# A change to a kernel

A Trainium2 kernel in raw Bass. Each change is traced through the code before it is run; then its result is given, and at the end why.

## The inputs

The reference program's inputs, by name, type and shape:

~~~text
r_bottom_output: float32 [2048, 128]
ids: int32 [2048, 26]
tbl_0: float32 [1250, 128]
tbl_1: float32 [1250, 128]
tbl_2: float32 [125000, 128]
tbl_3: float32 [12500, 128]
tbl_4: float32 [12500, 128]
tbl_5: float32 [12500, 128]
tbl_6: float32 [1000, 128]
tbl_7: float32 [12500, 128]
tbl_8: float32 [1250, 128]
tbl_9: float32 [12500, 128]
tbl_10: float32 [1000, 128]
tbl_11: float32 [12500, 128]
tbl_12: float32 [1000, 128]
tbl_13: float32 [12500, 128]
tbl_14: float32 [1000, 128]
tbl_15: float32 [1250, 128]
tbl_16: float32 [1000, 128]
tbl_17: float32 [1000, 128]
tbl_18: float32 [1000, 128]
tbl_19: float32 [1000, 128]
tbl_20: float32 [1250, 128]
tbl_21: float32 [1250, 128]
tbl_22: float32 [1000, 128]
tbl_23: float32 [12500, 128]
tbl_24: float32 [1250, 128]
tbl_25: float32 [1250, 128]
W_top1: float32 [479, 512]
b_top1: float32 [512]
W_top2: float32 [512, 256]
b_top2: float32 [256]
W_top3: float32 [256, 1]
~~~

## The kernel

This version passes the check below. Lines that stand in the diff are not repeated here, as marked.

~~~python
from contextlib import ExitStack
import concourse.bass as bass
from concourse import mybir
LOOKED_UP = 8
def choose_tables(rows):
    small = sorted(sorted(range(len(rows)), key=lambda t: (rows[t], t))[:LOOKED_UP])
    return [t for t in range(len(rows)) if t not in small], small
def pack_groups(places):
    wanted = {7: 24, 5: 18}
    groups, start = [], 0
    for k in range(places // 3):
        height = min(wanted.get(k, 3 * k + 2), places - 1)
        groups.append((start, height, [j for j in range(3 * k, 3 * k + 3) if j > 0]))
        start += height
    return groups
def pair_order(places, features):
    def row(i, j):
        a, b = sorted((features[i], features[j]))
        return a * places - a * (a + 1) // 2 + b - a - 1
    order = []
    for _, _, cols in pack_groups(places):
        for i in range(cols[-1]):
            order += [row(i, j) for j in cols if j > i]
    return order
def dlrm_tower(nc, bottom, ids, id_rows, tables, small_tables, w1, w1_bottom, b1, w2, b2, w3, y_out):
    f32, f32r, i32 = mybir.dt.float32, mybir.dt.float32r, mybir.dt.int32
    ACT = mybir.ActivationFunctionType
    ALU = mybir.AluOpType
    BATCH, D = bottom.shape
    P = 128
    TILE = P
    HALVES = 2
    UNIT = TILE * HALVES
    UNITS = BATCH // UNIT
    SLOTS = 2 * HALVES
    H1, H2 = w1.shape[1], w2.shape[1]
    N1, N2 = H1 // P, H2 // P
    GATHERED, K = len(tables), len(small_tables)
    E = GATHERED + 1
    PLACES = E + K
    FB = 4
    TURNS = -(-E // FB)
    EVAC = HALVES * TURNS + K
    J = PLACES - 1
    ROWS = small_tables[0].shape[0]
    RCH = 8
    RP = ROWS // RCH
    assert RP * RCH == ROWS and RP <= P and all(t.shape[0] == ROWS for t in small_tables)
    HOT = 4
    PIECES = K * RCH // HOT
    RING = 3
    assert RCH == 2 * HOT
    Q = 4
    QP = P // Q
    XB = 16
    BANKS = UNIT // Q // XB
    QX = UNIT // Q
    GROUPS = pack_groups(PLACES)
    PACK = 3
# ... lines 60 to 65 stand in the diff
            return ctx.enter_context(nc.sbuf_tensor(name, shape, dt))
        def pb(name, shape):
            return ctx.enter_context(nc.psum_tensor(name, shape, f32))
        def sem(name):
            return ctx.enter_context(nc.semaphore(name))
        emb = [sb(f"emb{s}", [P, E, D], f32) for s in range(SLOTS)]
        idx = [sb(f"idx{s}", [P, GATHERED], i32) for s in range(SLOTS)]
        xt = sb("xt", [P, UNIT, PLACES], f32)
        tab_hi = sb("tab_hi", [RP, K, RCH * D], f32r)
        tab_lo = sb("tab_lo", [RP, K, RCH * D], f32r)
        id_bc = sb("id_bc", [P, K, UNIT], i32)
        hot = sb("hot", [RP, RING, HOT, UNIT], f32r)
        row_i = sb("row_i", [P, RCH], i32)
        gram_hl = sb("gram_hl", [P, J, 2, QX], f32r)
        pairs = sb("pairs", [P, PACK, Q, 2, QX], f32r)
        bot_hi = sb("bot_hi", [P, UNIT], f32r)
        bot_lo = sb("bot_lo", [P, UNIT], f32r)
        w1_hi = sb("w1_hi", [P, CHUNKS, H1], f32r)
        w1_lo = sb("w1_lo", [P, CHUNKS, H1], f32r)
        w2_hi = sb("w2_hi", [P, N1, H2], f32r)
        w2_lo = sb("w2_lo", [P, N1, H2], f32r)
# ... lines 87 to 97 stand in the diff
            assert (at + width) * 4 <= tensor[:, :, :].free_nbytes()
            return flat[:, at:at + width]
        w1_stage = stage(emb[3], 0, PACK * H1)
        bottom_stage = stage(emb[3], PACK * H1, H1)
        w2_stage = stage(emb[2], 0, N1 * H2)
# ... lines 103 to 109 stand in the diff
        gathered = [[sem(f"gathered{s}_{g}") for g in range(TURNS)] for s in range(SLOTS)]
        idx_in = [sem(f"idx_in{s}") for s in range(SLOTS)]
        bottom_in = [sem(f"bottom_in{s}") for s in range(SLOTS)]
        stage_zero = sem("stage_zero")
        tab_in = [sem(f"tab_in{t}") for t in range(K)]
        w1_in = sem("w1_in")
        w2_in = sem("w2_in")
        small_in = sem("small_in")
        tab_hi_done = sem("tab_hi_done")
        tab_split = sem("tab_split")
        w_hi_done = sem("w_hi_done")
        w_split = sem("w_split")
        pad_zero = sem("pad_zero")
        ident_zero = sem("ident_zero")
        ident_ready = sem("ident_ready")
        rows_made = sem("rows_made")
        rows_ready = sem("rows_ready")
        tile_begun = sem("tile_begun")
        ids_in = sem("ids_in")
        hot_ready = sem("hot_ready")
        hot_first_used = sem("hot_first_used")
        turned_ready = sem("turned_ready")
        looked_up = sem("looked_up")
        xt_ready = sem("xt_ready")
        bot_hi_ready = sem("bot_hi_ready")
        bot_lo_ready = sem("bot_lo_ready")
        gram_ready = sem("gram_ready")
        gram_hi_ready = sem("gram_hi_ready")
        gram_lo_ready = sem("gram_lo_ready")
        packed = sem("packed")
        packed_by_pool = sem("packed_by_pool")
        layer1_done = sem("layer1_done")
        h1_hi_ready = sem("h1_hi_ready")
        h1_f_ready = sem("h1_f_ready")
        h1_lo_ready = sem("h1_lo_ready")
        layer2_done = sem("layer2_done")
        h2_ready = sem("h2_ready")
# ... lines 147 to 152 stand in the diff
        def first(u):
            return isinstance(u, int) and u == 0
        def last_unit(u):
# ... lines 156 to 170 stand in the diff
            with engine.Fori(0, pairs_of_units) as v:
                step(v * 2 + 1, 1)
# ... lines 173 to 182 stand in the diff
                to = pairs[start:start + height, PACK - len(cols):PACK, q, :, :]
# ... lines 184 to 197 stand in the diff
                sp.dma_start(tab_stage[t], small_tables[t].rearrange("(p c) d -> p (c d)", c=RCH))\
                  .then_inc(tab_in[t], 16)
            sp.dma_start(w2_stage.rearrange("p (k n) -> p k n", k=N1),
                         w2.rearrange("(k p) n -> p k n", p=P)).then_inc(w2_in, 16)
            sp.dma_start(bottom_stage, w1_bottom).then_inc(w1_in, 16)
            sp.dma_start(b1_sb[:, :], b1).then_inc(small_in, 16)
            sp.dma_start(b2_sb[:, :], b2).then_inc(small_in, 16)
            sp.dma_start(w3_sb[:, :], w3).then_inc(small_in, 16)
            sp.wait_ge(tab_split, 1)
            load_tile(1, 1)
            sp.wait_ge(stage_zero, 1)
            at = 0
            for start, _, cols in GROUPS:
                c0 = PACK - len(cols)
                whole, width = cols[0], len(cols)
                sp.dma_start(w1_stage[start:start + whole, c0 * H1:PACK * H1],
                             w1[at:at + whole * width, :].rearrange("(i c) n -> i (c n)", c=width))\
                  .then_inc(w1_in, 16)
                at += whole * width
                for i in range(cols[0], cols[-1]):
                    n = cols[-1] - i
                    sp.dma_start(w1_stage[start + i:start + i + 1, (PACK - n) * H1:PACK * H1],
                                 w1[at:at + n, :].rearrange("(a c) n -> a (c n)", a=1)).then_inc(w1_in, 16)
                    at += n
            sp.wait_ge(tab_split, K)
            sp.wait_ge(w_split, 1)
            load_tile(2, 2)
            sp.wait_ge(w_split, 2)
            load_tile(3, 3)
            def step(u, par):
                more = not isinstance(u, int) or u + 2 < UNITS
                if more:
                    sp.wait_ge(turned_ready, u * HALVES * TURNS + TURNS)
                    load_tile((u + 2) * HALVES, par * HALVES)
# ... lines 232 to 248 stand in the diff
            pool.wait_ge(ident_zero, 1)
            pool.affine_select(out=ident[:, :], in_=ident[:, :], compare_op=ALU.not_equal, fill=1.0,
                               base=0, pattern=[[-1, P]], channel_multiplier=1).then_inc(ident_ready, 1)
            pool.iota(row_i[:, :], pattern=[[1, RCH]], base=0, channel_multiplier=RCH).then_inc(rows_made, 1)
            with pool.Fori(0, UNITS // 2) as v:
                for s in range(SLOTS):
                    pool.wait_ge(idx_in[s], (v + 1) * 16)
                    pool.sem_inc(tile_begun, 1)
                    for g in range(TURNS):
                        for e in places_of(g):
                            if e == 0:
                                continue
                            pool.indirect_dma_start(
# ... lines 262 to 269 stand in the diff
                act.wait_ge(tab_in[t], 16)
                nc.scalar.activation(tab_hi[:, t, :], tab_stage[t], ACT.Copy).then_inc(tab_hi_done, 1)
            act.wait_ge(w2_in, 16)
            nc.scalar.activation(w2_hi[:, :, :].rearrange("p k n -> p (k n)"), w2_stage,
                                 ACT.Copy).then_inc(w_hi_done, 1)
            def w1_high():
                act.wait_ge(w1_in, (1 + sum(len(cols) for _, _, cols in GROUPS)) * 16)
                nc.scalar.activation(w1_hi[:, 0:PACK, :].rearrange("p c n -> p (c n)"), w1_stage,
# ... lines 278 to 355 stand in the diff
        def _(dve):
            nc.vector.memset(w1_stage, 0.0).then_inc(stage_zero, 1)
            nc.vector.memset(pairs[:, :, :, :, :].rearrange("p c q l x -> p (c q l x)").bitcast(f32), 0.0).then_inc(pad_zero, 1)
            nc.vector.memset(grams[:, 0, :], 0.0).then_inc(pad_zero, 1)
            nc.vector.memset(grams[:, 1, :], 0.0).then_inc(pad_zero, 1)
            dve.wait_ge(rows_made, 1)
            nc.vector.tensor_copy(row_of[:, 0:RCH], row_i[:, :]).then_inc(rows_ready, 1)
            dve.wait_ge(rows_ready, 1)
            def one_hot(u, n):
                t, c = n * HOT // RCH, n * HOT % RCH
                before, unit = n - RING, u
                if before < 0:
                    before, unit = max(m for m in range(PIECES) if m % RING == n % RING), u - 1
                if not first(u) or before == n - RING:
                    used = looked_up if before % 2 else hot_first_used
                    dve.wait_ge(used, unit * K + before // 2 + 1)
                nc.vector.tensor_tensor(
                    hot[:, n % RING, :, :],
                    id_bc[0:RP, t, :].unsqueeze(1).broadcast_to([RP, HOT, UNIT]),
                    row_of[0:RP, c:c + HOT].unsqueeze(2).broadcast_to([RP, HOT, UNIT]),
                    ALU.is_equal).then_inc(hot_ready, 1)
            dve.wait_ge(ids_in, 16)
            for n in range(RING):
                one_hot(0, n)
            for t in range(K):
                dve.wait_ge(tab_hi_done, t + 1)
                nc.vector.tensor_tensor(tab_lo[:, t, :], tab_stage[t], tab_hi[:, t, :].bitcast(f32),
# ... lines 383 to 394 stand in the diff
                    w1_lo[:, 0:PACK, :].rearrange("p c n -> p (c n)"), w1_stage,
                    w1_hi[:, 0:PACK, :].rearrange("p c n -> p (c n)").bitcast(f32), ALU.subtract)
# ... lines 397 to 442 stand in the diff
            pe.wait_ge(pad_zero, 3)
            def turn(u, par, n, h, g):
                s = par * HALVES + h
                if g == 0:
                    pe.wait_ge(bottom_in[s], (u - par) * 8 + 16)
# ... lines 448 to 458 stand in the diff
                    piece = (t * RCH + c) // HOT
                    if c % HOT == 0:
                        pe.wait_ge(hot_ready, u * PIECES + piece + 1)
                    for tab in (tab_hi, tab_lo):
                        last = nc.tensor.matmul(
                            out, tab[:, t, c * D:(c + 1) * D],
                            hot[:, piece % RING, c % HOT, :],
                            start=(c == 0 and tab is tab_hi), stop=(c == RCH - 1 and tab is tab_lo))
                    if c % HOT == HOT - 1 and c < RCH - 1:
                        last.then_inc(hot_first_used, 1)
                last.then_inc(looked_up, 1)
            def three_passes(out, terms):
                n = 0
                for whi, wlo, xhi, xlo in terms:
                    for w, x in ((whi, xhi), (wlo, xhi), (whi, xlo)):
# ... lines 474 to 490 stand in the diff
                terms.append((w1_hi[:, PACK, cols], w1_lo[:, PACK, cols], bot_hi[:, :], bot_lo[:, :]))
                three_passes(layer[:, n % 2, 0:UNIT], terms).then_inc(layer1_done, 1)
            def layer2(u):
                pe.wait_ge(h1_lo_ready, (u + 1) * N1)
                for m in range(N2):
                    cols = slice(m * P, (m + 1) * P)
                    terms = [(w2_hi[:, k, cols], w2_lo[:, k, cols], h1_hi[:, k, :], h1_lo[:, k, :])
                             for k in range(N1)]
                    three_passes(layer[:, m % 2, 0:UNIT], terms).then_inc(layer2_done, 1)
            def layer3(u):
                pe.wait_ge(h2_ready, (u + 1) * N2)
                for m in range(N2):
# ... lines 503 to 552 stand in the diff
def kernel(**inputs):
    import numpy as np
    import concourse.bacc as bacc
    from concourse.bass_utils import run_bass_kernel_spmd
    nc = bacc.Bacc("TRN2", target_bir_lowering=False, num_devices=1)
    arrays = {}
    def give(name, a):
        a = np.ascontiguousarray(a)
        arrays[name] = a
        return nc.dram_tensor(name, a.shape, mybir.dt.from_np(a.dtype), kind="ExternalInput").ap()
    def columns(a):
        return np.asarray(a).reshape(-1, 128).T
    large, small = choose_tables([inputs[f"tbl_{t}"].shape[0] for t in range(TABLES)])
    features = [0] + [t + 1 for t in large + small]
    places = len(features)
    order = pair_order(places, features)
    ids, w1 = np.asarray(inputs["ids"]), np.asarray(inputs["W_top1"])
    bottom = give("bottom", inputs["r_bottom_output"])
    y = nc.dram_tensor("y", (bottom.shape[0], 1), mybir.dt.float32, kind="ExternalOutput").ap()
    dlrm_tower(
        nc, bottom,
        give("ids_large", ids[:, large]),
        give("ids_small", ids[:, small].T),
        [give(f"tbl_{t}", inputs[f"tbl_{t}"]) for t in large],
        [give(f"tbl_{t}", inputs[f"tbl_{t}"]) for t in small],
        give("w1_pairs", w1[order]),
        give("w1_bottom", w1[len(order):]),
        give("b_top1", columns(inputs["b_top1"])),
        give("w_top2", inputs["W_top2"]),
        give("b_top2", columns(inputs["b_top2"])),
        give("w_top3", columns(inputs["W_top3"])),
        y)
    r = run_bass_kernel_spmd(nc, [arrays], core_ids=[0])
    return r.results[0]["y"]
~~~

## The check

Each version is built for the chip and then run in the instruction-level simulator with its race detector on. The run must end, and the outputs must be finite and agree with the reference within bounds. A version can fail by a data race, a semaphore race, a deadlock, NaN or inf, wrong values, a read of memory that it has not written, or a refusal by the build. The simulator fills memory that was never written with NaN and refuses most reads of bytes that still belong to an earlier tile.

## Change 1, to the kernel above

~~~diff
--- before.py
+++ after.py
@@ -60,6 +60,8 @@
     CHUNKS = PACK + 1
     assert sum(h for _, h, _ in GROUPS) == P
     PACKS = Q * len(GROUPS)
+    TURNED = 3
+    assert EVAC % TURNED == 0
     ctx = ExitStack()
     with ctx:
         def sb(name, shape, dt):
@@ -87,11 +89,11 @@
         w3_sb = sb("w3_sb", [P, N2], f32)
         b1_sb = sb("b1_sb", [P, N1], f32)
         b2_sb = sb("b2_sb", [P, N2], f32)
-        h1_f = sb("h1_f", [P, UNIT], f32)
+        h1_f = sb("h1_f", [P, 2, UNIT], f32)
         h1_hi = sb("h1_hi", [P, N1, UNIT], f32r)
         h1_lo = sb("h1_lo", [P, N1, UNIT], f32r)
         h2_sb = sb("h2_sb", [P, N2, UNIT], f32)
-        y_sb = sb("y_sb", [1, UNIT], f32)
+        y_sb = h2_sb[0:1, 0, :]
         ident = sb("ident", [P, P], f32)
         def stage(tensor, at, width):
             flat = tensor[:, :, :].rearrange("p a b -> p (a b)")
@@ -103,7 +105,7 @@
         spots = ([stage(emb[1], 0, RCH * D), stage(emb[2], N1 * H2, RCH * D)]
                  + [stage(xt, n * RCH * D, RCH * D) for n in range(K - 2)])
         tab_stage = [spot[0:RP, :] for spot in spots]
-        turned = pb("turned", [P, 2, FB * P])
+        turned = pb("turned", [P, TURNED, FB * P])
         grams = pb("grams", [P, 2, 512])
         layer = pb("layer", [P, 2, 512])
         row_of = pb("row_of", [P, 512])
@@ -147,6 +149,7 @@
         layer3_done = sem("layer3_done")
         y_ready = sem("y_ready")
         y_stored = sem("y_stored")
+        y_free = sem("y_free")
         block = ctx.enter_context(nc.Block())
         def places_of(g):
             return range(g * FB, min((g + 1) * FB, E))
@@ -156,15 +159,14 @@
             return isinstance(u, int) and u == UNITS - 1
         LOOKS = [("look", None, t) for t in range(K)]
         TURN0, TURN1 = ([("turn", h, g) for g in range(TURNS)] for h in range(HALVES))
-        def early(u):
-            if first(u):
-                return LOOKS + TURN0
-            mixed = []
-            for n in range(max(TURNS, K)):
-                mixed += LOOKS[n:n + 1] + TURN0[n:n + 1]
-            return mixed
-        LATE = [TURN1[0:2], TURN1[2:4], TURN1[4:]]
-        EARLY = K + TURNS
+        ITEMS = []
+        for n in range(K):
+            ITEMS.append(LOOKS[n])
+            if n < TURNS:
+                ITEMS.append(TURN0[n])
+            else:
+                ITEMS += TURN1[2 * (n - TURNS):2 * (n - TURNS) + 2]
+        EARLY = [item for item in ITEMS if item not in TURN1]
         def over_units(engine, step, apart=1):
             pairs_of_units = (UNITS - 1 - apart) // 2
             step(0, 0)
@@ -173,10 +175,15 @@
                 step(v * 2 + 2, 0)
             for u in range(1 + 2 * pairs_of_units, UNITS):
                 step(u, u % 2)
-        def gram_bank(bank):
-            src = grams[:, bank % 2, 0:XB * J].rearrange("p (x j) -> p j x", j=J)
-            at = bank * XB
-            return src, [gram_hl[:, :, part, at:at + XB] for part in range(2)]
+        def fills_of(u):
+            if not last_unit(u):
+                return [(range(Q), n * XB) for n in range(BANKS)]
+            return [(tiles, n * XB) for tiles in (range(0, Q // 2), range(Q // 2, Q)) for n in range(BANKS)]
+        def gram_fill(u, n):
+            tiles, at = fills_of(u)[n]
+            rows = slice(tiles[0] * QP, (tiles[-1] + 1) * QP)
+            src = grams[rows, n % 2, 0:XB * J].rearrange("p (x j) -> p j x", j=J)
+            return src, [gram_hl[rows, :, part, at:at + XB] for part in range(2)]
         def send_packs(engine, numbers, done):
             for number in numbers:
                 (start, height, cols), q = GROUPS[number // Q], number % Q
@@ -184,14 +191,19 @@
                 of = gram_hl[q * QP:q * QP + height, cols[0] - 1:cols[-1], :, :]
                 engine.dma_start(to.rearrange("p c l x -> p c (l x)").bitcast(f32),
                                  of.rearrange("p j l x -> p j (l x)").bitcast(f32)).then_inc(done, 16)
-        turn_of = "sync scalar gpsimd sync scalar sync gpsimd scalar sync gpsimd scalar sync gpsimd sync scalar sync gpsimd scalar"
-        LAST_PACKS = {name: [n for n in reversed(range(PACKS)) if turn_of.split()[n % 18] == name]
-                      for name in ("sync", "scalar", "gpsimd")}
+        ACT_PACKS = range(1, PACKS, 4)
+        SP_PACKS = [n for n in range(PACKS) if n not in ACT_PACKS]
+        FIRST_PACKS, SECOND_PACKS = ([n for n in range(PACKS) if n % Q in tiles]
+                                     for tiles in ((0, 1), (2, 3)))
+        SHARE = "sync scalar gpsimd sync scalar sync gpsimd scalar sync".split() * 2
+        SECOND = {name: [n for n, by in zip(SECOND_PACKS, SHARE) if by == name]
+                  for name in ("sync", "scalar", "gpsimd")}
         @block.sync
         def _(sp):
             def load_tile(t, s):
                 sp.dma_start(idx[s][:, :], ids[bass.ds(t * TILE, TILE), :]).then_inc(idx_in[s], 16)
                 sp.dma_start(emb[s][:, 0, :], bottom[bass.ds(t * TILE, TILE), :]).then_inc(bottom_in[s], 16)
+            sp.sem_inc(y_free, 1)
             load_tile(0, 0)
             sp.dma_start(id_bc[:, :, :], id_rows[:, 0:UNIT].partition_broadcast(P)).then_inc(ids_in, 16)
             for t in range(K):
@@ -232,17 +244,23 @@
                     sp.wait_ge(turned_ready, (u + 1) * HALVES * TURNS)
                     load_tile((u + 2) * HALVES + 1, par * HALVES + 1)
                 sp.wait_ge(gram_lo_ready, (u + 1) * BANKS)
-                send_packs(sp, LAST_PACKS["sync"] if last_unit(u) else range(PACKS), packed)
-                if not first(u):
+                if last_unit(u):
+                    send_packs(sp, FIRST_PACKS, packed)
                     store(u - 1)
+                    sp.wait_ge(gram_lo_ready, (u + 2) * BANKS)
+                    send_packs(sp, SECOND["sync"], packed)
+                else:
+                    send_packs(sp, SP_PACKS, packed)
+                    if not first(u):
+                        store(u - 1)
             def store(u):
                 sp.wait_ge(y_ready, u + 1)
-                sp.dma_start(
-                    y_out[bass.ds(u * UNIT, UNIT), :].rearrange("(h q x) c -> c q h x", h=HALVES, q=Q),
-                    y_sb[:, :].rearrange("a (q h x) -> a q h x", q=Q, h=HALVES)).then_inc(y_stored, 16)
+                sp.dma_start(y_out[bass.ds(u * UNIT, UNIT), :].rearrange("b c -> c b"), y_sb)\
+                  .then_inc(y_stored, 16)
+                sp.wait_ge(y_stored, (u + 1) * 16)
+                sp.sem_inc(y_free, 1)
             over_units(sp, step, apart=3)
             store(UNITS - 1)
-            sp.wait_ge(y_stored, UNITS * 16)
         @block.gpsimd
         def _(pool):
             pool.memset(ident[:, :], 0.0).then_inc(ident_zero, 1)
@@ -262,8 +280,8 @@
                                 emb[s][:, e, :], None, tables[e - 1],
                                 bass.IndirectOffsetOnAxis(ap=idx[s][:, e - 1:e], axis=0),
                             ).then_inc(gathered[s][g], 16)
-            pool.wait_ge(gram_lo_ready, UNITS * BANKS)
-            send_packs(pool, LAST_PACKS["gpsimd"], packed_by_pool)
+            pool.wait_ge(gram_lo_ready, (UNITS + 1) * BANKS)
+            send_packs(pool, SECOND["gpsimd"], packed_by_pool)
         @block.scalar
         def _(act):
             for t in range(K):
@@ -278,78 +296,95 @@
                                      ACT.Copy).then_inc(w_hi_done, 1)
                 nc.scalar.activation(w1_hi[:, PACK, :], bottom_stage, ACT.Copy).then_inc(w_hi_done, 1)
                 act.wait_ge(small_in, 3 * 16)
-            def to_xt(u, par, items, n):
-                for kind, h, k in items:
-                    src = turned[:, (par * EVAC + n) % 2, :]
-                    if kind == "turn":
-                        act.wait_ge(turned_ready, (u * HALVES + h) * TURNS + k + 1)
-                        e = places_of(k)
-                        dst = xt[:, h * TILE:(h + 1) * TILE, e[0]:e[-1] + 1]
-                        src = src[:, 0:len(e) * P].rearrange("p (e b) -> p b e", b=P)
-                    else:
-                        act.wait_ge(looked_up, u * K + k + 1)
-                        dst, src = xt[:, :, E + k], src[:, 0:UNIT]
-                    nc.scalar.activation(dst, src, ACT.Copy).then_inc(xt_ready, 1)
-                    n += 1
-                return n
-            def gram_high(u, bank):
-                act.wait_ge(gram_ready, u * BANKS + bank + 1)
-                src, (hi, _) = gram_bank(bank)
+            def to_xt(u, n, item):
+                kind, h, k = item
+                src = turned[:, n % TURNED, :]
+                if kind == "turn":
+                    act.wait_ge(turned_ready, (u * HALVES + h) * TURNS + k + 1)
+                    e = places_of(k)
+                    dst = xt[:, h * TILE:(h + 1) * TILE, e[0]:e[-1] + 1]
+                    src = src[:, 0:len(e) * P].rearrange("p (e b) -> p b e", b=P)
+                else:
+                    act.wait_ge(looked_up, u * K + k + 1)
+                    dst, src = xt[:, :, E + k], src[:, 0:UNIT]
+                nc.scalar.activation(dst, src, ACT.Copy).then_inc(xt_ready, 1)
+            def next_ids(u):
+                act.wait_ge(hot_ready, (u + 1) * PIECES)
+                act.dma_start(id_bc[:, :, :], id_rows[:, bass.ds((u + 1) * UNIT, UNIT)].partition_broadcast(P))\
+                   .then_inc(ids_in, 16)
+            def gram_high(u, n):
+                act.wait_ge(gram_ready, u * BANKS + n + 1)
+                src, (hi, _) = gram_fill(u, n)
                 nc.scalar.activation(hi, src, ACT.Copy).then_inc(gram_hi_ready, 1)
             def bottom_high(u):
                 act.wait_ge(gram_ready, u * BANKS + 3)
-                nc.scalar.activation(
-                    bot_hi[:, :].rearrange("p (q h x) -> p q h x", q=Q, h=HALVES),
-                    xt[:, :, 0].rearrange("p (h q x) -> p q h x", q=Q, h=HALVES),
-                    ACT.Copy).then_inc(bot_hi_ready, 1)
-            def h1_high(u, n):
-                act.wait_ge(layer1_done, u * N1 + n + 1)
-                nc.scalar.activation(h1_hi[:, n, :], layer[:, n % 2, 0:UNIT], ACT.Relu,
-                                     bias=b1_sb[:, n:n + 1]).then_inc(h1_hi_ready, 1)
+                nc.scalar.activation(bot_hi[:, :], xt[:, :, 0], ACT.Copy).then_inc(bot_hi_ready, 1)
+            def h1_high(u, parts):
+                for n in parts:
+                    if n >= 2:
+                        act.wait_ge(h1_lo_ready, u * N1 + n - 1)
+                    act.wait_ge(layer1_done, u * N1 + n + 1)
+                    out = layer[:, n % 2, 0:UNIT]
+                    nc.scalar.activation(h1_f[:, n % 2, :], out, ACT.Relu, bias=b1_sb[:, n:n + 1])\
+                      .then_inc(h1_f_ready, 1)
+                    nc.scalar.activation(h1_hi[:, n, :], out, ACT.Relu, bias=b1_sb[:, n:n + 1])\
+                      .then_inc(h1_hi_ready, 1)
             def h2_out(u):
+                act.wait_ge(y_free, u + 1)
                 for m in range(N2):
                     act.wait_ge(layer2_done, u * N2 + m + 1)
                     nc.scalar.activation(h2_sb[:, m, :], layer[:, m % 2, 0:UNIT], ACT.Relu,
                                          bias=b2_sb[:, m:m + 1]).then_inc(h2_ready, 1)
             def y_row(u):
-                if not first(u):
-                    act.wait_ge(y_stored, u * 16)
                 act.wait_ge(layer3_done, u + 1)
-                nc.scalar.activation(y_sb[:, :], layer[0:1, 0, 0:UNIT], ACT.Copy).then_inc(y_ready, 1)
+                nc.scalar.activation(y_sb, layer[0:1, 0, 0:UNIT], ACT.Copy).then_inc(y_ready, 1)
             def step(u, par):
-                if not first(u):
+                if first(u):
+                    act.wait_ge(tab_split, K)
+                else:
                     act.wait_ge(gram_ready, u * BANKS)
+                    act.wait_ge(gram_lo_ready, u * BANKS)
                     act.wait_ge(bot_lo_ready, u)
+                packs = list(ACT_PACKS)
+                for n, item in enumerate(EARLY if last_unit(u) else ITEMS):
+                    to_xt(u, n, item)
+                    if item == LOOKS[-1]:
+                        if not last_unit(u):
+                            next_ids(u)
+                        if first(u):
+                            w1_high()
+                    elif not first(u) and packs:
+                        send_packs(act, [packs.pop(0)], packed)
+                assert first(u) or not packs
+                if first(u):
+                    for n in range(BANKS):
+                        gram_high(u, n)
+                    bottom_high(u)
+                    return
+                h1_high(u - 1, (0, 1))
+                act.wait_ge(packed, u * PACKS * 16)
+                gram_high(u, 0)
+                h1_high(u - 1, (2, 3))
+                gram_high(u, 1)
+                gram_high(u, 2)
+                if not last_unit(u):
+                    bottom_high(u)
+                    h2_out(u - 1)
+                    gram_high(u, 3)
+                    y_row(u - 1)
                 else:
-                    act.wait_ge(tab_split, K)
-                n = to_xt(u, par, early(u), 0)
-                if not last_unit(u):
-                    act.wait_ge(hot_ready, (u + 1) * PIECES)
-                    act.dma_start(id_bc[:, :, :], id_rows[:, bass.ds((u + 1) * UNIT, UNIT)].partition_broadcast(P))\
-                       .then_inc(ids_in, 16)
-                n = to_xt(u, par, LATE[0], n)
-                n = to_xt(u, par, LATE[1], n)
-                if first(u):
-                    w1_high()
-                else:
-                    act.wait_ge(packed, u * PACKS * 16)
-                gram_high(u, 0)
-                gram_high(u, 1)
-                n = to_xt(u, par, LATE[2], n)
-                if not first(u):
-                    for part in range(N1):
-                        h1_high(u - 1, part)
-                gram_high(u, 2)
-                gram_high(u, 3)
-                bottom_high(u)
-                if not first(u):
+                    gram_high(u, 3)
                     h2_out(u - 1)
                     y_row(u - 1)
+                    for n, item in enumerate(TURN1):
+                        to_xt(u, len(EARLY) + n, item)
+                    bottom_high(u)
+                    for n in range(BANKS, 2 * BANKS):
+                        gram_high(u, n)
+                    act.wait_ge(gram_lo_ready, (u + 2) * BANKS)
+                    send_packs(act, SECOND["scalar"], packed)
             over_units(act, step)
-            act.wait_ge(gram_lo_ready, UNITS * BANKS)
-            send_packs(act, LAST_PACKS["scalar"], packed)
-            for part in range(N1):
-                h1_high(UNITS - 1, part)
+            h1_high(UNITS - 1, range(N1))
             h2_out(UNITS - 1)
             y_row(UNITS - 1)
         @block.vector
@@ -383,12 +418,12 @@
                                         ALU.subtract).then_inc(tab_split, 1)
                 if t < 4:
                     one_hot(0, RING + t)
-            for n in range(RING + 4, PIECES):
-                one_hot(0, n)
             dve.wait_ge(w_hi_done, 1)
             nc.vector.tensor_tensor(
                 w2_lo[:, :, :].rearrange("p k n -> p (k n)"), w2_stage,
                 w2_hi[:, :, :].rearrange("p k n -> p (k n)").bitcast(f32), ALU.subtract).then_inc(w_split, 1)
+            for n in range(RING + 4, PIECES):
+                one_hot(0, n)
             def w1_low():
                 dve.wait_ge(w_hi_done, 3)
                 nc.vector.tensor_tensor(
@@ -397,46 +432,53 @@
                 nc.vector.tensor_tensor(w1_lo[:, PACK, :], bottom_stage, w1_hi[:, PACK, :].bitcast(f32),
                                         ALU.subtract).then_inc(w_split, 1)
                 dve.wait_ge(small_in, 3 * 16)
-            def gram_low(u, bank):
-                dve.wait_ge(gram_hi_ready, u * BANKS + bank + 1)
-                src, (hi, lo) = gram_bank(bank)
+            def gram_low(u, n):
+                dve.wait_ge(gram_hi_ready, u * BANKS + n + 1)
+                src, (hi, lo) = gram_fill(u, n)
                 nc.vector.tensor_tensor(lo, src, hi.bitcast(f32), ALU.subtract).then_inc(gram_lo_ready, 1)
             def bottom_low(u):
                 dve.wait_ge(bot_hi_ready, u + 1)
-                nc.vector.tensor_tensor(
-                    bot_lo[:, :].rearrange("p (q h x) -> p q h x", q=Q, h=HALVES),
-                    xt[:, :, 0].rearrange("p (h q x) -> p q h x", q=Q, h=HALVES),
-                    bot_hi[:, :].rearrange("p (q h x) -> p q h x", q=Q, h=HALVES).bitcast(f32),
-                    ALU.subtract).then_inc(bot_lo_ready, 1)
-            def h1_low(u):
-                for n in range(N1):
+                nc.vector.tensor_tensor(bot_lo[:, :], xt[:, :, 0], bot_hi[:, :].bitcast(f32),
+                                        ALU.subtract).then_inc(bot_lo_ready, 1)
+            def h1_low(u, parts):
+                for n in parts:
+                    dve.wait_ge(h1_f_ready, u * N1 + n + 1)
                     dve.wait_ge(h1_hi_ready, u * N1 + n + 1)
-                    if not (first(u) and n == 0):
-                        dve.wait_ge(h1_lo_ready, u * N1 + n)
-                    nc.vector.tensor_scalar(h1_f[:, :], layer[:, n % 2, 0:UNIT], b1_sb[:, n:n + 1], 0.0,
-                                            ALU.add, ALU.max).then_inc(h1_f_ready, 1)
-                    dve.wait_ge(h1_f_ready, u * N1 + n + 1)
-                    nc.vector.tensor_tensor(h1_lo[:, n, :], h1_f[:, :], h1_hi[:, n, :].bitcast(f32),
+                    nc.vector.tensor_tensor(h1_lo[:, n, :], h1_f[:, n % 2, :], h1_hi[:, n, :].bitcast(f32),
                                             ALU.subtract).then_inc(h1_lo_ready, 1)
             def step(u, par):
                 if first(u):
                     w1_low()
+                    gram_low(u, 0)
                 else:
                     for n in range(RING, PIECES):
                         one_hot(u, n)
-                if not last_unit(u):
+                    h1_low(u - 1, (0, 1))
+                    gram_low(u, 0)
+                    h1_low(u - 1, (2, 3))
+                gram_low(u, 1)
+                gram_low(u, 2)
+                if last_unit(u):
+                    gram_low(u, 3)
+                    bottom_low(u)
+                    for n in range(BANKS, 2 * BANKS):
+                        gram_low(u, n)
+                    return
+                if first(u):
+                    gram_low(u, 3)
+                    bottom_low(u)
                     dve.wait_ge(ids_in, (u + 2) * 16)
                     for n in range(RING):
                         one_hot(u + 1, n)
-                gram_low(u, 0)
-                gram_low(u, 1)
-                if not first(u):
-                    h1_low(u - 1)
-                gram_low(u, 2)
-                gram_low(u, 3)
-                bottom_low(u)
+                else:
+                    bottom_low(u)
+                    dve.wait_ge(ids_in, (u + 2) * 16)
+                    for n in range(RING - 1):
+                        one_hot(u + 1, n)
+                    gram_low(u, 3)
+                    one_hot(u + 1, RING - 1)
             over_units(dve, step)
-            h1_low(UNITS - 1)
+            h1_low(UNITS - 1, range(N1))
         @block.tensor
         def _(pe):
             pe.wait_ge(ident_ready, 1)
@@ -448,11 +490,11 @@
                 e = places_of(g)
                 pe.wait_ge(gathered[s][g], ((u - par) * 8 + 16) * len([x for x in e if x]))
                 for k, place in enumerate(e):
-                    last = nc.tensor.transpose(turned[:, (par * EVAC + n) % 2, k * P:(k + 1) * P],
+                    last = nc.tensor.transpose(turned[:, n % TURNED, k * P:(k + 1) * P],
                                                emb[s][:, place, :], ident[:, :])
                 last.then_inc(turned_ready, 1)
-            def look_up(u, par, n, t):
-                out = turned[:, (par * EVAC + n) % 2, 0:UNIT]
+            def look_up(u, n, t):
+                out = turned[:, n % TURNED, 0:UNIT]
                 if first(u):
                     pe.wait_ge(tab_split, t + 1)
                 for c in range(RCH):
@@ -474,17 +516,20 @@
                         last = nc.tensor.matmul(out, w, x, start=(n == 0), stop=(n == 3 * len(terms) - 1))
                         n += 1
                 return last
-            def layer1(u, n):
+            def layer1(u, parts):
+                for n in parts:
+                    layer1_part(u, n)
+            def layer1_part(u, n):
+                if first(u) and n == 0:
+                    pe.wait_ge(w_split, 2)
                 if n == 0:
-                    by_pool = len(LAST_PACKS["gpsimd"]) * 16 if last_unit(u) else 0
+                    by_pool = len(SECOND["gpsimd"]) * 16 if last_unit(u) else 0
                     pe.wait_ge(packed, (u + 1) * PACKS * 16 - by_pool)
                     if by_pool:
                         pe.wait_ge(packed_by_pool, by_pool)
                     pe.wait_ge(bot_lo_ready, u + 1)
-                    if not first(u):
-                        pe.wait_ge(y_ready, u)
                 if n >= 2:
-                    pe.wait_ge(h1_lo_ready, u * N1 + n - 1)
+                    pe.wait_ge(h1_hi_ready, u * N1 + n - 1)
                 cols = slice(n * P, (n + 1) * P)
                 terms = [(w1_hi[:, c, cols], w1_lo[:, c, cols], pairs[:, c, :, 0, :], pairs[:, c, :, 1, :])
                          for c in range(PACK)]
@@ -503,50 +548,57 @@
                     last = nc.tensor.matmul(layer[0:1, 0, 0:UNIT], w3_sb[:, m:m + 1], h2_sb[:, m, :],
                                             start=(m == 0), stop=(m == N2 - 1))
                 last.then_inc(layer3_done, 1)
-            def gram(u, bank):
-                h, x0 = bank * XB // QP, bank * XB % QP
-                if not first(u) or bank >= 2:
-                    pe.wait_ge(gram_lo_ready, u * BANKS + bank - 1)
-                for x in range(XB):
-                    for q in range(Q):
-                        b = h * TILE + q * QP + x0 + x
-                        last = nc.tensor.matmul(
-                            grams[QP * q:QP * q + J, bank % 2, x * J:(x + 1) * J],
-                            xt[:, b, 0:J], xt[:, b, 1:PLACES], start=True, stop=True)
-                last.then_inc(gram_ready, 1)
+            def gram(u, fills):
+                for n in fills:
+                    if not first(u) or n >= 2:
+                        pe.wait_ge(gram_lo_ready, u * BANKS + n - 1)
+                    tiles, at = fills_of(u)[n]
+                    for x in range(XB):
+                        for q in tiles:
+                            b = q * QX + at + x
+                            last = nc.tensor.matmul(
+                                grams[QP * q:QP * q + J, n % 2, x * J:(x + 1) * J],
+                                xt[:, b, 0:J], xt[:, b, 1:PLACES], start=True, stop=True)
+                    last.then_inc(gram_ready, 1)
             def to_xt(u, par, items, n):
                 for kind, h, k in items:
-                    if not (first(u) and n < 2):
-                        pe.wait_ge(xt_ready, u * EVAC + n - 1)
+                    if not first(u) or n >= TURNED:
+                        pe.wait_ge(xt_ready, u * EVAC + n - TURNED + 1)
                     if kind == "turn":
                         turn(u, par, n, h, k)
                     else:
-                        look_up(u, par, n, k)
+                        look_up(u, n, k)
                     n += 1
-                return n
             def step(u, par):
-                n = to_xt(u, par, early(u), 0)
-                pe.wait_ge(xt_ready, u * EVAC + EARLY)
-                gram(u, 0)
-                n = to_xt(u, par, LATE[0], n)
-                gram(u, 1)
-                n = to_xt(u, par, LATE[1], n)
-                n = to_xt(u, par, LATE[2], n)
-                if first(u):
-                    pe.wait_ge(w_split, 2)
-                    pe.wait_ge(small_in, 3 * 16)
-                else:
-                    for part in range(N1):
-                        layer1(u - 1, part)
-                pe.wait_ge(xt_ready, (u + 1) * EVAC)
-                gram(u, 2)
-                gram(u, 3)
-                if not first(u):
+                if last_unit(u):
+                    to_xt(u, par, EARLY, 0)
+                    layer1(u - 1, (0, 1))
+                    pe.wait_ge(xt_ready, u * EVAC + len(EARLY))
+                    gram(u, [0])
+                    layer1(u - 1, (2, 3))
+                    gram(u, [1, 2, 3])
                     layer2(u - 1)
                     layer3(u - 1)
+                    to_xt(u, par, TURN1, len(EARLY))
+                    pe.wait_ge(xt_ready, (u + 1) * EVAC)
+                    gram(u, range(BANKS, 2 * BANKS))
+                    return
+                to_xt(u, par, ITEMS, 0)
+                if first(u):
+                    pe.wait_ge(xt_ready, (u + 1) * EVAC)
+                    gram(u, range(BANKS))
+                    pe.wait_ge(small_in, 3 * 16)
+                    return
+                layer1(u - 1, (0, 1))
+                pe.wait_ge(xt_ready, (u + 1) * EVAC)
+                gram(u, [0])
+                layer1(u - 1, (2, 3))
+                gram(u, [1, 2])
+                layer2(u - 1)
+                gram(u, [3])
+                layer3(u - 1)
             over_units(pe, step)
-            for part in range(N1):
-                layer1(UNITS - 1, part)
+            layer1(UNITS - 1, range(N1))
             layer2(UNITS - 1)
             layer3(UNITS - 1)
 TABLES = 26
~~~

### Trace

1. Hunks in order.
- Constants: `TURNED = 3`, `EVAC % TURNED == 0`.
- Buffers: `h1_f` becomes `[P, 2, UNIT]`; `y_sb` becomes a view of `h2_sb`; `turned` goes from 2 to 3 banks; semaphore `y_free` is added.
- Orders: `ITEMS` and `EARLY` replace `early`/`LATE`; `fills_of`/`gram_fill` replace `gram_bank`, with 8 fills in the last unit.
- Packs: `ACT_PACKS`, `SP_PACKS`, `FIRST_PACKS`, `SECOND`.
- SP: natural-order store, `y_free`, split last unit. Pool: new final count.
- ACT: new step order, `h1_f` written here. DVE: `w2_lo` earlier, no PSUM read of `layer`.
- PE: `w_split` moved into `layer1_part`, the `y_ready` wait dropped, layers and grams interleaved.

2. Numbers. TABLES is 26, so GATHERED=18, K=8, E=19, PLACES=27, TURNS=5, EVAC=18, J=26, BANKS=4. Heights 2+5+8+11+14+18+20+24+26 = 128, so PACKS=36. 18 % 3 = 0, so slot `n % 3` continues over units. PSUM: `turned` 3, `grams` 2, `layer` 2, `row_of` 1, which is 8 banks; the Trainium skill's PSUM page gives 8. SBUF: `h1_f` adds 1 KiB, `y_sb` frees 1 KiB.

3. `ITEMS` is L0 T0 L1 T1 L2 T2 L3 T3 L4 T4 L5 U0 U1 L6 U2 U3 L7 U4 (U = half 1): 18 items. `EARLY` keeps 13. Item n waits `xt_ready >= u*18+n-2`, which means item n-3 has been evacuated: the same slot. For u≥1, n=0 the value is u*18-2, item 15 of the unit before, slot 0. The last unit continues at n=13. Closed.

4. Does start-up lock? ACT waits `tab_split` 8 before any evacuation. PE can issue L0, T0, L1 without `xt_ready`. DVE: t=0 then one_hot 3 (needs piece 0 used, L0), t=1 then one_hot 4 (L0 done), t=2 then one_hot 5 (piece 2 used, L1), t=3 then one_hot 6 (L1 done). L1 sits in the third slot and needs `tab_split` 2 and pieces 2, 3, all present. Then t=4..7 need only `tab_hi_done`, so 8 is reached. T0 needs slot 0's gather, issued by Pool without help from ACT. With `w2_lo` ahead of one_hot 7, DVE needs `w_hi_done` 1, which ACT gives before its step. `w1_high` waits loads that SP issues after `tab_split` 1. No cycle.

5. Is the moved `w_split` wait executed? `if first(u) and n == 0` sees u = `v*2+1-1` inside the hardware loop, not an int, so `first` is false and the wait vanishes when the loop is non-empty. Who orders `w1_lo`, then? `layer1_part` waits `bot_lo_ready` 1; `bottom_low(0)` is on DVE after `w1_low`, and the Trainium skill's PSUM page calls VectorE's queue strict FIFO with engine updates at completion. DVE itself waited `w_hi_done` 3, covering `w1_hi`. `small_in` is waited for in step 0. So that path closes it.

6. Removed `pe.wait_ge(y_ready, u)`: can layer1 part 0 overwrite bank 0 while ACT's `y_row` reads it? `layer1(u-1)` runs after the items of step u; item 3 onwards waits `xt_ready >= u*18+1`, an ACT instruction behind `y_row(u-2)`. In the last step `y_row(u-1)` precedes TURN1, and PE waits all of `xt_ready` before the final layer1. Ordered.

7. `layer` and `h1_f`. Part 2 waits `h1_hi_ready` of part 0; ACT issues the `h1_f` read before the hi read, and DVE no longer touches the bank. `h1_high` for n≥2 waits `h1_lo_ready` n-1, so slot n%2 has been read. Across units, ACT's `gram_lo_ready >= u*4` covers DVE's earlier `h1_low`. `layer2` waits all `h1_lo`; `h2_out` waits `layer2_done`, so a later `h1_hi` write is after those reads.

8. `y_sb` inside `h2_sb`. `y_row` waits `layer3_done`, so PE has read row 0. The next `h2_out(u)` waits `y_free` u+1: initial 1 plus one per completed store, each behind `wait_ge(y_stored, (u+1)*16)`. Act step u needs `store(u-2)`, sent in SP step u-1 after packs. SP's packs precede the store, and ACT's `packed` wait needs only those and ACT's own 9, not the store. No cycle.

9. Packs, middle unit: SP 27 plus ACT 9 (q=1) = 36. ACT sends one per item other than L7: 17 slots, or 12 in the last unit, so the assert holds. `gram_high(u,0)` waits `packed` u*576, so `gram_hl` is free. `pairs` rewriting: SP waits fill 3 of u, behind layer1(u-1) on PE; ACT in step u waits `gram_ready` u*4, behind layer1(u-2). Last unit: SP 18 + 8, ACT 6, Pool 4; PE waits 36*16-64, exactly the 32 others, plus Pool's 64.

10. Gram layout. b = q*64+at+x; `pairs[:, c, :, part, :]` reads (q,x), which is b; `bot_hi` and the store are now natural order too. Last unit fills 0..3 use q=0,1, b<128, needing looks and TURN0: PE waits u*18+13. Fills 4..7 use partitions 64..127. Fill n waits fill n-2's low. Rows 26..31 of each quadrant were zeroed by the memsets that `pad_zero` 3 covers.

11. Does the last `bottom_high` read fresh `xt`? Its `gram_ready >= u*4+3` is already met, and U0 (n=13) wrote `xt[:,128:256,0:4]` on the same engine. U3 (n=16) on PE waits `xt_ready` u*18+14, meaning U0 has landed; ACT waits that U3's `turned_ready` before evacuating it, ahead of `bottom_high`. U1..U4 write other columns. Hence the read is ordered, by a longer path than before.

12. Middle and last cross-engine order. PE: L1(0,1), gram 0, L1(2,3), gram 1,2, layer2, gram 3, layer3. ACT: h1 0,1, gram 0, h1 2,3, gram 1,2, bottom, h2, gram 3, y. DVE: h1 0,1, gram 0, h1 2,3, gram 1,2, bottom, hots, gram 3. Each wait points backwards; `ids_in` comes from ACT's items. `bottom_high` waits gram 2, behind layer1's reads of `bot_hi`. Last: gram 6 waits fill 4's low, behind `bottom_low`, which ACT feeds before fill 4. No cycle.

13. Weighing: no fault found. The riskiest new access is the last unit's `bottom_high`, closed by U3's `turned_ready`; next is `w1_lo`, closed by `bot_lo_ready`. The forecast is a pass.

Verdict before the run: it passes the check (chance of passing: 83 in 100).

### Result

The version passed the check.

## Why change 1 passed

A near version failed with a data race:

~~~text
RaceCondition: Single-core race (core 0)
WRITE(xt) without proper synchronization with prior op READ(xt) which is DVE instruction #211, but this WRITE is only synchronized with DVE instructions through #209.
Prior Instruction I-1503 : DVE TensorTensor wait:S[bot_hi_ready]>=8 out=[dt.float32r@bot_lo_set:[[256, 128], [1, 256]]] in=[dt.float32@xt_set:[[6912, 128], [27, 256]], dt.float32@bot_hi_set:[[256, 128], [1, 256]]] op=AluOpType.subtract  update:S[bot_lo_ready]++1
[cut]
~~~

From that version to this one:

~~~diff
--- before.py
+++ after.py
@@ -368,6 +368,6 @@
                 gram_high(u, 1)
                 gram_high(u, 2)
-                bottom_high(u)
                 if not last_unit(u):
+                    bottom_high(u)
                     h2_out(u - 1)
                     gram_high(u, 3)
@@ -379,4 +379,5 @@
                     for n, item in enumerate(TURN1):
                         to_xt(u, len(EARLY) + n, item)
+                    bottom_high(u)
                     for n in range(BANKS, 2 * BANKS):
                         gram_high(u, n)
@@ -459,6 +460,7 @@
                 gram_low(u, 2)
                 if last_unit(u):
+                    gram_low(u, 3)
                     bottom_low(u)
-                    for n in range(3, 2 * BANKS):
+                    for n in range(BANKS, 2 * BANKS):
                         gram_low(u, n)
                     return
~~~

The tightest place is column 0 of `xt` in the last unit, where half 1 is turned only after the first four gram fills. `bottom_high` and `bottom_low` both read all 256 rows of `xt[:, :, 0]`, while `to_xt` of U0, the first item of `TURN1`, rewrites rows 128 to 255 of places 0 to 3.

The deciding rule is in the code: a wait orders only what the awaited increment follows. `bottom_low` waits `bot_hi_ready`. ACT now issues the last unit's `bottom_high(u)` after `TURN1`, so that increment follows the rewrite. For ACT's own read, U3 (item 16) is transposed only after `xt_ready >= u*18+14`, the value U0's evacuation gives, and ACT waits for U3 before `bottom_high`.

The near version issued `bottom_high(u)` before `TURN1`. Its message names the DVE subtraction reading `xt` under `bot_hi_ready>=8` (#211), with a later write to `xt` synchronised only through #209. The writer is cut: likely U0's copy. Fill 3 in PE's `gram(u, [1, 2, 3])` waits for fill 1's low, likely #209, and nothing ACT then awaits covers `bottom_low`. Half 1 of the bottom input would also be stale there (not run).

Moving `gram_low(u, 3)` ahead of `bottom_low` breaks no printed cycle; its separate effect is not run.

On a chip. No chip run of this version is shown, and a pass in the simulator leaves that open.

The trace in hindsight. Step 11 decided it: U3 at n=16 waits u*18+14, which is U0's increment, and `bottom_high` comes after U3. It proves ACT's read fresh but does not spell out the DVE side, which was the near version's fault: `bottom_low` against `TURN1`'s write. Step 12 only touches this, with `bottom_low` fed by ACT before fill 4.

The recounts hold: heights sum to 128, PSUM to 8 banks, and the final packs to 18+8+6+4 = 36. The pass settles in the simulator the vanished `w_split` wait of step 5, the dropped `y_ready` wait of step 6 and the start-up order of step 4. None of these rests on a left-out line.

To carry over. When a special last iteration delays part of a buffer's writes, check every reader of the whole buffer on each engine, and confirm that a wait its engine passes before the read (or, for that engine's own writes, an explicit drain) covers the delayed writes that it reads.
